# A change to a kernel

A Trainium2 kernel in raw Bass. Each change is traced through the code before it is run; then its result is given, and at the end why.

## The inputs

From the reference program:

~~~python
kernel_name = 'mk_early_fusion_d1_tok_img768_r4_62c36d'
~~~

The reference program's inputs, by name, type and shape:

~~~text
x: float32 [4, 32, 128, 128]
txt: float32 [4, 128, 192]
L0_tok_conv_w: float32 [128, 32, 8, 8]
L0_tok_conv_b: float32 [128]
L0_tok_ln1_g: float32 [2, 128]
L0_tok_ln1_b: float32 [2, 128]
L0_tok_qkv_w: float32 [2, 128, 1536]
L0_tok_out_w: float32 [2, 512, 128]
L0_tok_out_b: float32 [2, 128]
L0_tok_ln2_g: float32 [2, 128]
L0_tok_ln2_b: float32 [2, 128]
L0_tok_ff1_w: float32 [2, 128, 512]
L0_tok_ff1_b: float32 [2, 512]
L0_tok_ff2_w: float32 [2, 512, 128]
L0_tok_ff2_b: float32 [2, 128]
L0_tok_lnf_g: float32 [128]
L0_tok_lnf_b: float32 [128]
L0_tok_head_w: float32 [128, 192]
L0_tok_head_b: float32 [192]
L0_attn_g: float32 [512, 512]
L0_attn_attention_mask: float32 [1, 512]
L0_attn_Wq: float32 [192, 192]
L0_attn_bq: float32 [192]
L0_attn_Wv: float32 [192, 192]
L0_attn_bv: float32 [192]
L0_ffn_norm_scale: float32 [192]
L0_ffn_gate_w: float32 [16, 192]
L0_ffn_gate_b: float32 [16]
L0_ffn_mlp1_w: float32 [16, 768, 192]
L0_ffn_mlp1_b: float32 [16, 768]
L0_ffn_mlp2_w: float32 [16, 192, 384]
L0_ffn_mlp2_b: float32 [16, 192]
~~~

## The kernel

This version passes the check below. Parts that the changes do not touch are left out, as marked.

~~~python
import concourse.bass as bass
from concourse import mybir
from contextlib import ExitStack
import math
P = 128
NB, NPIX, D, KT = 4, 256, 128, 16
NT_IMG = NB * NPIX // P
LAYERS, INNER, HD, MLP = 2, 512, 64, 512
NPAIR = INNER // P
C, NH, DH = 192, 12, 16
NT = 12
KEYB = 12
QS = 1536
CB = C - P
QG = 4
QW = QS // QG
STK = 52
STKW = 64
ROW2 = 64
E, TOPK, FF = 16, 4, 384
BUCKET = QS + P
BIAS_BANK = (3, 4, 5, 0, 1, 2)
SPARE = E * BUCKET
MT = (TOPK * QS - E) // P + E
NSPARE = MT - TOPK * NT
COMB = C + CB
TOKEN = COMB + E
RW = TOKEN + 1
NW = 4
W1C = 2 * FF + FF
HROW = P // 2
DUMP = NT * P
LANE = [("conv", 0)]
# ... lines 34 to 36 left out
FIRST_LANE = LANE + [("S0", 0), ("S1", 0), ("S2", 0)]
TEXT_LANE = [("N", 0), ("PT", 0), ("PP", 0)]
CLOSE = [("PT", 0, 0), ("PP", 0, None), ("D2", 1, 3), ("H", 0, 1), ("T", LAYERS, 2), ("PP", 0, 0), ("T", LAYERS, 3),
         ("PT", 0, 1), ("H", 0, 2), ("H", 0, 3), ("S0", 0, 0), ("PP", 0, 1), ("PT", 0, 2), ("PT", 0, 3),
         ("S1", 0, 0), ("S2", 0, 0), ("PP", 0, 2), ("PP", 0, 3)]
def schedule():
    lanes = [(len(LANE) - 5 + i, TEXT_LANE, None, (6 * i + 2, 6 * i + 5)) for i in range(2)]
    lanes += [(b, LANE if b else FIRST_LANE, b, (3 * b, 3 * b + 1)) for b in range(NB)]
    order = [(*lane[slot - start], b, tiles) for slot in range(len(LANE) + NB - 1)
             for start, lane, b, tiles in lanes if 0 <= slot - start < len(lane)]
    order[1:3] = [order[2], order[1]]
    names = [job[:3] for job in order]
    begin = names.index(("PP", 0, None), names.index(("PP", 0, None)) + 1)
    named = dict(zip(names[begin:], order[begin:]))
    order[begin:] = [named[name] for name in CLOSE]
    return order
NORMS = ("conv", "C", "D2", "H", "N")
ACC_JOBS = {"conv": 2, "A": 2, "K": 1, "C": 2, "D2": 2, "H": 2}
ACT_JOBS = {"T": 1, "A": 2, "D1": 2, "PT": 1, "PP": 2}
TOK_ACC, TOK_ACT = [sum(_jobs.get(_s, 0) for _s, *_ in schedule()) for _jobs in (ACC_JOBS, ACT_JOBS)]
def fusion_kernel(nc, patches, conv_w, cols, rows, qkv_w, out_w, ff1_w, ff2_w, head_w, txt,
                  wqv_a, wqv_b, gate_a, gate_b, nscale, w1_a, w1_b, w2, b2, out, xs):
    f32, f16, i32, u32 = mybir.dt.float32, mybir.dt.float16, mybir.dt.int32, mybir.dt.uint32
    ALU, ACT, AX = mybir.AluOpType, mybir.ActivationFunctionType, mybir.AxisListType
    ctx = ExitStack()
    with ctx:
        def sb(name, shape, dt=f32):
            return ctx.enter_context(nc.sbuf_tensor(name, shape, dt))
        def sem(name):
            return ctx.enter_context(nc.semaphore(name))
        ps = ctx.enter_context(nc.psum_tensor("ps", [P, 8 * 512], f32))
        def bank(i):
            return ps[:, i * 512:(i + 1) * 512]
        big = sb("big", [P, E * 2 * 768 + E * 3 * C])
        at = [0]
        def carve(n):
            at[0] += n
            return big[:, at[0] - n:at[0]]
# ... lines 75 to 96 left out
        xt = [carve(RW) for _ in range(NW)]
# ... lines 98 to 124 left out
        over = mid[:, 128:128 + E * NT].rearrange("p (e t) -> p e t", e=E)
# ... lines 126 to 130 left out
        w_all = mid[:, 6720:6720 + MT]
# ... lines 132 to 134 left out
        glu = [mid[:, 896 + i * FF:1280 + i * FF] for i in range(2)]
        lin = [mid[:, 1664 + i * FF:2048 + i * FF] for i in range(2)]
        sig = [mid[:, 2432 + i * FF:2816 + i * FF] for i in range(2)]
        prod = [mid[:, 3200 + i * FF:3584 + i * FF] for i in range(2)]
        actv = [mid[:, 3968 + i * FF:4352 + i * FF] for i in range(2)]
        yt = [mid[:, 5504 + i * C:5696 + i * C] for i in range(NW)]
        v_dram = nc.dram_tensor("v_dram", (QS, C), f32, kind="Internal").ap()
        w1_cat = nc.dram_tensor("w1_cat", (E * P, W1C), f32, kind="Internal").ap()
        odd_sum = nc.dram_tensor("odd_sum", (DUMP + P, C), f32, kind="Internal").ap()
# ... lines 144 to 176 left out
        headw_sb = o_nrm[:]
        ej_i, row_i, exrow_i = [o_nrm[0:1, MT * i:MT * (i + 1)].bitcast(i32) for i in range(3)]
        ln = sb("ln", [P, C])
        headb_sb = ln[:]
# ... lines 181 to 238 left out
        xT_ready = sem("xT_ready")
        h_done, glu_ready, lin_ready, sig_ready = sem("h_done"), sem("glu_ready"), sem("lin_ready"), sem("sig_ready")
        prod_ready, actv_ready = sem("prod_ready"), sem("actv_ready")
        y_psum, y_sb = sem("y_psum"), sem("y_sb")
        y_ready2, y_out = sem("y_ready2"), [sem("y_out0"), sem("y_out1")]
        zero_sums, sums_joined = sem("zero_sums"), sem("sums_joined")
        gd_ready, wexp_ready, token_ready = sem("gd_ready"), sem("wexp_ready"), sem("token_ready")
        combT_psum, combT_ready = sem("combT_psum"), sem("combT_ready")
        bias_psum, bias_added = sem("bias_psum"), sem("bias_added")
        out_init, plan_consts = sem("out_init"), sem("plan_consts")
        NCONST = 17
        def head_base(n):
            return 4 * n - 6 if not isinstance(n, int) or n >= 2 else 1
        def held_wait(eng, s, value):
            if not isinstance(value, int):
                value = eng.snap(value)
                eng.wait_ge(consts_ready, NCONST)
            eng.wait_ge(s, value)
        class Chain:
            def __init__(self, eng, s):
                self.eng, self.sem, self.base, self.n = eng, s, 0, 0
            def __call__(self, ins, held=False):
                self.n += 1
                ins.then_inc(self.sem, 1)
                (held_wait if held else type(self.eng).wait_ge)(self.eng, self.sem, self.base + self.n)
            def rebase(self, base):
                self.base, self.n = base, 0
        DVE_STEPS = 23
        POOL_STEPS = 2
        block = ctx.enter_context(nc.Block())
        @block.sync
        def _(sp):
# ... lines 271 to 298 left out
            def stacks(n, par):
                sp.wait_ge(stack_ready, n + 1)
                if n >= 2:
                    sp.wait_ge(scores_ready, (n - 1) * KEYB)
                sp.dma_start_transpose(out=keysT[par].rearrange("c (h n) -> c h n", n=P), in_=key_flat).then_inc(stack_in, 16)
                sp.dma_start_transpose(out=qrysT[par][:, 0:8 * P].rearrange("c (j n) -> c j n", n=P),
                                       in_=qry_flat).then_inc(stack_in, 16)
# ... lines 306 to 342 left out
            sp.wait_ge(w1_joined, 16 * 6)
            sp.wait_ge(plan_ready, 1)
            def load_weights(j, q):
                if not isinstance(j, int) or j >= NW:
                    sp.wait_ge(h_done, j * 2 - (2 * NW - 2))
                row = sp.value_load(exrow_i[0:1, bass.ds(j, 1)], min_val=0, max_val=(E - 1) * P)
                sp.dma_start(w1_tile[q], w1_cat[bass.ds(row, P), :]).then_inc(w1_in[q], 16)
            def load_rows(j, q):
                if not isinstance(j, int) or j >= NW:
                    sp.wait_ge(x_read, j - (NW - 1))
                    sp.wait_ge(x_copied, j - (NW - 1))
                row = sp.value_load(row_i[0:1, bass.ds(j, 1)], min_val=0, max_val=SPARE + (NSPARE - 1) * P)
                sp.dma_start(xt[q], xs[bass.ds(row, P), :]).then_inc(x_in[q], 16)
            load_weights(0, 0)
            for k in range(2):
                sp.wait_ge(rows_out[k], 16 * (TOPK * NT // 2 + 1))
            for j in range(NW):
                load_rows(j, j)
                if j + 1 < NW:
                    load_weights(j + 1, j + 1)
            with sp.Fori(1, MT // NW) as i:
                for q in range(NW):
                    load_rows(i * NW + q, q)
                    load_weights(i * NW + q, q)
            for j in range(MT // NW * NW, MT):
                load_rows(j, j % NW)
                load_weights(j, j % NW)
        @block.gpsimd
        def _(pool):
            step = Chain(pool, pool_step)
            nc.gpsimd.memset(ident[:], 0.0).then_inc(consts_ready, 1)
            nc.gpsimd.memset(ones[:], 1.0).then_inc(consts_ready, 1)
            nc.gpsimd.memset(ones16[:], 1.0).then_inc(consts_ready, 1)
            pool.wait_ge(consts_ready, 3)
            nc.gpsimd.affine_select(out=ident[:], in_=ident[:], compare_op=ALU.not_equal, fill=1.0, base=0,
                                    pattern=[[-1, P]], channel_multiplier=1).then_inc(consts_ready, 1)
            nc.gpsimd.affine_select(out=tri[:], in_=ones16[:], compare_op=ALU.is_gt, fill=0.0, base=0,
                                    pattern=[[1, P]], channel_multiplier=-1).then_inc(consts_ready, 1)
            nc.gpsimd.memset(zero_rows[:], 0.0).then_inc(consts_ready, 1)
            nc.gpsimd.memset(phalf[:], 0.5).then_inc(consts_ready, 1)
            nc.gpsimd.memset(nhalf[:], -0.5).then_inc(consts_ready, 1)
            nc.gpsimd.memset(mid[:, 2048:4096], 0.0).then_inc(consts_ready, 1)
            nc.gpsimd.memset(seen[:], 0.0).then_inc(consts_ready, 1)
            nc.gpsimd.memset(euler[:], math.e).then_inc(consts_ready, 1)
            for dst, pat, per_partition in ((iota_e, [[1, E]], 0), (bucket0, [[BUCKET, E]], 0), (token_no, [[P, NT]], 1)):
                nc.gpsimd.iota(dst[:], pattern=pat, base=0, channel_multiplier=per_partition,
                               allow_small_or_imprecise_dtypes=True).then_inc(consts_ready, 1)
            for i, dst in enumerate((*hnT[0], tT)):
                pool.wait_ge(consts_ready, NCONST - 3 + i)
                nc.gpsimd.memset(dst[CB:CB + 1, P:2 * P], 1.0).then_inc(consts_ready, 1)
            pool.wait_ge(consts_ready, NCONST)
            step(nc.gpsimd.iota(zero_rows[:, TOKEN:RW].bitcast(u32), pattern=[[0, 1]], base=DUMP, channel_multiplier=1))
            for k in range(2):
                pool.dma_start(out[DUMP + k * CB:DUMP + (k + 1) * CB, :],
                               zero_rows[k * CB:(k + 1) * CB, 0:C]).then_inc(rows_out[k], 16)
            t_norm, before_attention = {}, [True] * NB
            pool.wait_ge(rows_in, 16)
            def ln_rstd(i, n):
                pool.wait_ge(mv_ready, i + 1)
                v, m, r = vps[i % 2], mv[i % 2], rstd[i % 2]
                step(nc.gpsimd.tensor_scalar(v[:, 0:n], m[:, 0:n, 1], 1e-5, None, ALU.add))
                nc.gpsimd.tensor_tensor(r[:, 0:n], v[:, 0:n], nhalf[:, 0:n], ALU.pow).then_inc(rstd_ready, 1)
            def norm_root(n):
                pool.wait_ge(ss_ready, n + 1)
                nc.gpsimd.tensor_tensor(nrm[:], ss[:], phalf[:, 0:NH], ALU.pow).then_inc(nrm_ready, 1)
            norms, qs, jobs = 0, 0, 0
            for stage, l, b, tiles in schedule():
# ... lines 410 to 427 left out
                if stage == "T" and l < LAYERS:
                    pool.wait_ge(y_ready, t_norm[b])
                    off = D * (1 + l) if before_attention[b] else D * (3 + l)
                    before_attention[b] = not before_attention[b]
                    x = x_res[:, 2 * b:2 * b + 2, :]
                    nc.gpsimd.tensor_tensor(x, x, rows_sb[:, off:off + D].unsqueeze(1).broadcast_to([P, 2, D]),
                                            ALU.add).then_inc(xbias_ready, 1)
                if stage == "Q":
                    for t in (2 * b, 2 * b + 1):
# ... lines 437 to 439 left out
                        nc.gpsimd.tensor_tensor(v, v, qrec[:, t, :].unsqueeze(2).broadcast_to([P, 8, HD]),
                                                ALU.mult).then_inc(qnorm_ready, 1)
                if stage in NORMS:
                    ln_rstd(norms, 2)
# ... lines 444 to 450 left out
            def head_v(n, r):
                nc.gpsimd.tensor_copy(vhead[r][:, :, 0:DH], v_perm[:, :, bass.ds(n * DH, DH)]).then_inc(vhead_ready, 1)
            def route(r):
                pool.wait_ge(onrm_ready, r + 1)
                hr = h_res[:, bass.ds(r, 1), :].rearrange("p a c -> p (a c)")
                nc.gpsimd.tensor_tensor(hr, hr, o_nrm[:], ALU.add).then_inc(h_ready, 1)
            def route2(r):
                held_wait(pool, lmv_ready, r + 1)
                step(nc.gpsimd.tensor_scalar(vps[0][:, 0:1], mv[0][:, 0, 1:2], 1e-5, None, ALU.add))
                nc.gpsimd.tensor_tensor(rstd[0][:, 0:1], vps[0][:, 0:1], nhalf[:, 0:1], ALU.pow).then_inc(lrstd_ready, 1)
                held_wait(pool, ms_ready, r + 1)
                step(nc.gpsimd.tensor_scalar(mse[:], ms[:], 1.0 / C, 1e-5, ALU.mult, ALU.add))
                nc.gpsimd.tensor_tensor(rms[:], mse[:], nhalf[:, 0:1], ALU.pow).then_inc(rms_ready, 1)
            def base_add(r):
                hr = h_res[:, bass.ds(r, 1), :].rearrange("p a c -> p (a c)")
                nc.gpsimd.tensor_tensor(hr, hr, ln[:], ALU.add).then_inc(base_ready, 1)
            def weights(r):
                held_wait(pool, gd_ready, r + 1)
                nc.gpsimd.tensor_tensor(wexp[:], euler[:], gd[:], ALU.pow).then_inc(wexp_ready, 1)
            def scatter(r, par):
                held_wait(pool, slots_ready, r + 1)
                for k in range(TOPK):
                    nc.gpsimd.indirect_dma_start(
                        xs[:, :], bass.IndirectOffsetOnAxis(ap=slot_u[par][:, k:k + 1], axis=0),
                        t_row[par][:], None).then_inc(rows_out[par], 16)
            def pool_head(n, par, old=True, prep2=True):
                pool.wait_ge(oacc_ready, n)
                head_v(n + 1, 1 - par)
                if old:
                    weights(n - 2)
                if prep2:
                    norm_root(n + 2)
                route(n - 1)
                route2(n - 1)
                base_add(n - 1)
                if old:
                    scatter(n - 2, par)
            pool.wait_ge(v_in, 16 * NB)
            head_v(0, 0)
            pool.wait_ge(buckets_zero, 16 * E)
            head_v(1, 1)
            norm_root(2)
            pool_head(1, 1, old=False)
            before = step.n
            with pool.Fori(0, 4) as i:
                for p in (0, 1):
                    step.rebase(i * (2 * POOL_STEPS) + (before + POOL_STEPS * p))
                    pool_head(i * 2 + (2 + p), p)
                    assert step.n == POOL_STEPS, step.n
            step.rebase(before + 8 * POOL_STEPS)
            pool_head(NT - 2, 0, prep2=False)
            nc.gpsimd.iota(edges, pattern=[[P, NT]], base=0, channel_multiplier=0,
                           allow_small_or_imprecise_dtypes=True).then_inc(plan_consts, 1)
            route(NT - 2)
            weights(NT - 3)
            route2(NT - 2)
            base_add(NT - 2)
            scatter(NT - 3, 1)
            weights(NT - 2)
            route(NT - 1)
            route2(NT - 1)
            scatter(NT - 2, 0)
            weights(NT - 1)
            base_add(NT - 1)
            scatter(NT - 1, 1)
            def expert(j, r, before=None):
                if before is not None:
                    pool.wait_ge(y_out[r], before)
                pool.wait_ge(sig_ready, j + 1)
                pool.wait_ge(prod_ready, j + 1)
                if not isinstance(j, int) or j >= 2:
                    pool.wait_ge(y_psum, j - 1)
                nc.gpsimd.tensor_tensor(actv[r], prod[r], sig[r], ALU.mult).then_inc(actv_ready, 1)
            def add_rows(j, q, before):
                r = q % 2
                if before is not None:
                    pool.wait_ge(y_out[r], before)
                held_wait(pool, y_ready2, j + 1)
                nc.gpsimd.indirect_dma_start(
                    sums[r], bass.IndirectOffsetOnAxis(ap=tok_idx[q], axis=0), yt[q], None,
                    compute_op=ALU.add).then_inc(y_out[r], 16)
            expert(0, 0)
            expert(1, 1)
            expert(2, 0)
            pool.wait_ge(out_init, 16)
            add_rows(0, 0, None)
            expert(3, 1)
            pool.wait_ge(zero_sums, 16)
            add_rows(1, 1, None)
            expert(4, 0)
            add_rows(2, 2, 16)
            expert(5, 1)
            add_rows(3, 3, 16)
            with pool.Fori(1, MT // NW) as i:
                for q in range(NW):
                    expert(i * NW + (q + 2), q % 2, i * 32 + q // 2 * 16)
                    add_rows(i * NW + q, q, None)
            expert(MT - 1, 0)
            for j in range(MT // NW * NW, MT):
                add_rows(j, j % NW, j // 2 * 16)
            pool.wait_ge(y_out[0], 16 * (MT // 2 + 1))
            pool.wait_ge(y_out[1], 16 * (MT // 2))
            pool.dma_start(out[0:DUMP, :].rearrange("(a b) c -> a (b c)", b=6),
                           odd_sum[0:DUMP, :].rearrange("(a b) c -> a (b c)", b=6),
                           max_dma_last_dim=4608, accum_op=ALU.add).then_inc(sums_joined, 16)
            pool.wait_ge(sums_joined, 16)
        @block.tensor
        def _(pe):
            acc, acts, kts = [0], [0], [0]
            def acc_job():
                if acc[0] >= 2:
                    pe.wait_ge(acc_taken, acc[0] - 1)
                acc[0] += 1
                return bank((acc[0] - 1) % 2)
            def act_job():
                if acts[0] >= 2:
                    pe.wait_ge(act_taken, acts[0] - 1)
                acts[0] += 1
                return bank(2 + (acts[0] - 1) % 2)
            b7 = bank(7)
            pe.wait_ge(consts_ready, NCONST)
            trks, trqs, ctxws = 0, 0, 0
            norms, qs, pts = 0, 0, 0
            norm_of, t_job, kt_of, v_job, trk_of, trq_of, ctx_job, ctxw_of, hid_job, pt_of, half_of = ({} for _ in range(11))
            for stage, l, b, tiles in schedule():
                mine = (2 * b, 2 * b + 1) if b is not None else ()
                if stage == "conv" and b < 2:
                    tile = [acc_job()[:, 0:D] for s in range(2)]
                    for k in range(KT):
                        if k * 4 % KT == 0:
                            pe.wait_ge(convw_in[k * 4 // KT], 16)
                            pe.wait_ge((patch0_in, patch1_in)[b][k * 4 // KT], 16)
                        for s in range(2):
# ... lines 584 to 723 left out
            SETS = [ps[:, 0:QS], ps[:, QS:2 * QS]]
            oacc = bank(6)
            def scores(n_par, kb, s):
                if s is not None:
                    pe.wait_ge(probs_ready, s)
                for c, row, q0 in ((0, 0, 0), (2, ROW2, 256), (1, 0, 512)):
                    last = nc.tensor.matmul(SETS[kb % 2][:, c * 512:(c + 1) * 512],
                                            keysT[n_par][row:row + STK, kb * P:(kb + 1) * P],
                                            qrysT[n_par][row:row + STK, q0:q0 + 512], start=True, stop=True,
                                            tile_position=(row, 0))
                last.then_inc(scores_ready, 1)
            def weighted(n, par, kb):
                if kb == 0:
                    pe.wait_ge(vhead_ready, n + 1)
                    pe.wait_ge(oacc_ready, n)
                pe.wait_ge(probs_ready, n * KEYB + (kb + 1))
                for g in range(QG):
                    last = nc.tensor.matmul(oacc[32 * g:32 * g + 32, 0:QW], vhead[par][:, kb, :],
                                            probs[kb % 4][:, g * QW:(g + 1) * QW], start=(kb == 0),
                                            stop=(kb == KEYB - 1), tile_position=(0, 32 * g))
                last.then_inc(probs_used, 1)
            def out_transpose(r, job):
                pe.wait_ge(tr_taken, job)
                pe.wait_ge(oacc_ready, r + 1)
                for c in range(3):
                    last = nc.tensor.transpose(b7[:, c * P:(c + 1) * P], o_acc[:, c * P:(c + 1) * P], ident[:])
                last.then_inc(tr_ready, 1)
            def t_transpose(r, par, job):
                pe.wait_ge(tr_taken, job)
                pe.wait_ge(t_ready, r + 1)
                nc.tensor.transpose(b7[:, 0:P], t_row[par][:, 0:P], ident[:])
                nc.tensor.transpose(b7[0:CB, P:2 * P], t_row[par][:, P:C], ident[:]).then_inc(tr_ready, 1)
            def logits(job):
                pe.wait_ge(tr_taken, job)
                nc.tensor.matmul(b7[:, 0:E], tT[:, 0:P], gatea_sb[:], start=True, stop=False)
                nc.tensor.matmul(b7[:, 0:E], tT[0:CB + 1, P:2 * P], gateb_sb[:], start=False, stop=True).then_inc(tr_ready, 1)
            def ranks(r, job):
                pe.wait_ge(tr_taken, job)
                pe.wait_ge(mask_ready, r + 1)
                nc.tensor.matmul(b7[:, 0:E], tri[:], mask[:], start=True, stop=False)
                nc.tensor.matmul(b7[:, 0:E], ones16[:], seen[:], start=False, stop=True).then_inc(tr_ready, 1)
            def counts(job):
                pe.wait_ge(tr_taken, job)
                pe.wait_ge(slots_ready, NT)
                nc.tensor.matmul(b7[:, 0:E], ones16[:], seen[:], start=True, stop=True).then_inc(tr_ready, 1)
# ... lines 769 to 771 left out
                def ahead(kb):
                    if kb < KEYB:
                        scores(par, kb, n * KEYB + (kb - 1))
                    elif not last:
                        scores(1 - par, kb - KEYB, n * KEYB + (kb - 1))
# ... lines 777 to 811 left out
            pe_head(1, 1, old=False)
            with pe.Fori(0, 4) as i:
                for p in (0, 1):
                    pe_head(i * 2 + (2 + p), p)
# ... lines 816 to 823 left out
            def weighted_bias(pair):
                for s in range(2):
                    t = 2 * pair + s
                    last = nc.tensor.matmul(bank(BIAS_BANK[pair])[:, s * C:s * C + C], combT[:, t * P:(t + 1) * P], b2_sb,
                                            start=True, stop=True)
                last.then_inc(bias_psum, 1)
# ... lines 830 to 854 left out
            def x_transpose(j, q, n_loaded):
                pe.wait_ge(x_in[q], n_loaded)
                o = bank(7 * (q % 2))
                nc.tensor.transpose(o[:, 0:P], xt[q][:, 0:P], ident[:])
                nc.tensor.transpose(o[:, P:2 * P], xt[q][:, P:2 * P], ident[:]).then_inc(x_read, 1)
            def mlp1(j, q, n_loaded, narrow_first=False):
                r = q % 2
                pe.wait_ge(xT_ready, j + 1)
                pe.wait_ge(w1_in[q], n_loaded)
                if not isinstance(j, int) or j >= 2:
                    pe.wait_ge(lin_ready, j - 1)
                banks = [bank(1 + 2 * half + r) for half in range(2)]
                def wide(begins, ends):
                    for half in range(2):
                        for c in range(3):
                            last = nc.tensor.matmul(banks[half][:, c * P:(c + 1) * P],
                                                    w1_t[q][:, half * FF + c * P:half * FF + (c + 1) * P], xtT[r][:, 0:P],
                                                    start=begins and c == 0, stop=ends and c == 2)
                        if ends:
                            last.then_inc(h_done, 1)
                def narrow(begins, ends):
                    for c in range(3):
                        for half in range(2):
                            rows_ = slice(HROW * half, HROW * half + CB)
                            last = nc.tensor.matmul(banks[half][:, c * P:(c + 1) * P], w1_h[q][rows_, c * P:(c + 1) * P],
                                                    xtT[r][rows_, P:2 * P], start=begins and c == 0, stop=ends and c == 2,
                                                    tile_position=(HROW * half, 0))
                            if ends and c == 2:
                                last.then_inc(h_done, 1)
# ... lines 884 to 889 left out
            def mlp2(j, r):
                ex = pe.value_load(ej_i[0:1, bass.ds(j, 1)], min_val=0, max_val=E - 1)
                pe.wait_ge(actv_ready, j + 1)
                if not isinstance(j, int) or j >= 2:
                    pe.wait_ge(y_sb, j - 1)
                for c in range(3):
                    last = nc.tensor.matmul(bank(5 + r)[:, 0:C], actv[r][:, c * P:(c + 1) * P],
                                            w2_sb[:, bass.ds((ex * 3 + c) * C, C)], start=(c == 0), stop=(c == 2))
                last.then_inc(y_psum, 1)
            def two_tiles(j, q, loaded):
                mlp1(j, q, loaded + 16)
                mlp1(j + 1, q + 1, loaded + 16, narrow_first=True)
                x_transpose(j + 2, (q + 2) % NW, loaded + 16 * ((q + 2) // NW + 1))
                if not isinstance(j, int) or j + 3 < MT:
                    x_transpose(j + 3, (q + 3) % NW, loaded + 16 * ((q + 3) // NW + 1))
            x_transpose(0, 0, 16)
# ... lines 906 to 909 left out
            mlp2(1, 1)
            with pe.Fori(1, MT // NW) as i:
                for q in (0, 2):
                    two_tiles(i * NW + q, q, i * 16)
                    mlp2(i * NW + (q - 2), 0)
                    mlp2(i * NW + (q - 1), 1)
            two_tiles(MT - 3, 0, MT // NW * 16)
            mlp2(MT - 5, 0)
            mlp1(MT - 1, 2, MT // NW * 16 + 16)
            for j in range(MT - 4, MT):
                mlp2(j, j % 2)
        @block.scalar
        def _(act):
            acts = [0]
            def act_job():
                acts[0] += 1
                act.wait_ge(act_ready, acts[0])
                return bank(2 + (acts[0] - 1) % 2)
            act.wait_ge(cols_in, 16)
            kts, trks, acc, pts, half = 0, 0, 0, 0, {}
            for stage, l, b, tiles in schedule():
                if stage == "T":
# ... lines 932 to 934 left out
                    src = act_job()
                    nc.scalar.activation(yT[:, b * NPIX:(b + 1) * NPIX], src[:, 0:NPIX], ACT.Identity,
                                         bias=cols_sb[:, o:o + 1], scale=cols_sb[:, g:g + 1]).then_inc(act_taken, 1)
                if stage == "A":
                    for hp in range(2):
                        act.wait_ge(kmax_ready, kts + 1)
                        for s in range(2):
                            h = 2 * hp + s
# ... lines 943 to 946 left out
                    for t in (2 * b, 2 * b + 1):
                        src = act_job()
                        nc.scalar.activation(v_tok[t], src, ACT.Identity).then_inc(act_taken, 1)
                    for s in range(2):
                        act.wait_ge(acc_taken, acc + s + 1)
                        nc.scalar.activation(q_tok[2 * b + s], q_tok[2 * b + s], ACT.Exp).then_inc(qexp_ready, 1)
                if stage == "B":
                    for t in (2 * b, 2 * b + 1):
                        trks += 1
                        act.wait_ge(trk_ready, trks)
                        nc.scalar.activation(k_tok[:, t, :], bank(7), ACT.Identity).then_inc(trk_taken, 1)
                if stage == "D1":
                    for hp in range(2):
# ... lines 960 to 965 left out
                if stage == "PT":
                    src = act_job().rearrange("p (s n) -> p s n", s=2)
                    both = hnT_both[pts % 2]
                    pts += 1
                    nc.scalar.activation(both[:, :, 0:P], src[:, :, 0:P], ACT.Identity)
                    nc.scalar.activation(both[0:CB, :, P:2 * P], src[0:CB, :, P:2 * P], ACT.Identity).then_inc(act_taken, 1)
                if stage == "PP":
                    for t in tiles:
                        src = act_job()
                        nc.scalar.activation(qv[:, t, :], src[:, 0:2 * C], ACT.Identity).then_inc(act_taken, 1)
                acc += ACC_JOBS.get(stage, 0)
            SETS = [ps[:, 0:QS], ps[:, QS:2 * QS]]
            def act_head(n):
                for kb in range(KEYB):
                    act.wait_ge(scores_ready, n * KEYB + (kb + 1))
                    if not isinstance(n, int) or n * KEYB + kb >= 4:
                        act.wait_ge(probs_used, n * KEYB + kb - 3)
                    nc.scalar.activation(probs[kb % 4], SETS[kb % 2], ACT.Exp, scale=0.5).then_inc(probs_ready, 1)
                    if kb == 1 and not (isinstance(n, int) and n == 0):
                        sums_copy(n)
            def sums_copy(n):
                act.wait_ge(probs_used, n * KEYB)
                nc.scalar.activation(o_acc[:], bank(6)[:, 0:QW], ACT.Identity).then_inc(oacc_ready, 1)
            act_head(0)
            with act.Fori(1, NT) as i:
                act_head(i)
            sums_copy(NT)
            for i, cols_ in enumerate((slice(0, (NT - 2) * P), slice((NT - 2) * P, NT * P))):
                act.wait_ge(combT_psum, i + 1)
                nc.scalar.activation(combT[:, cols_], ps[0:E, cols_], ACT.Identity).then_inc(combT_ready, 1)
            act.wait_ge(plan_ready, 1)
            def x_copy(j, q):
                ex = act.value_load(ej_i[0:1, bass.ds(j, 1)], min_val=0, max_val=E - 1)
                act.wait_ge(x_read, j + 1)
                o = bank(7 * (q % 2))
                nc.scalar.activation(xtT[q % 2], o[:, 0:2 * P], ACT.Identity).then_inc(xT_ready, 1)
                nc.scalar.activation(w_all[:, bass.ds(j, 1)], xt[q][:, bass.ds(ex + COMB, 1)], ACT.Identity)
                nc.scalar.activation(tok_all[:, bass.ds(j, 1)], xt[q][:, TOKEN:RW].bitcast(u32),
                                     ACT.Identity).then_inc(x_copied, 1)
            def sigmoid(j, r):
                act.wait_ge(glu_ready, j + 1)
                nc.scalar.activation(sig[r], glu[r], ACT.Sigmoid, scale=1.702).then_inc(sig_ready, 1)
            def y_tile(j, q, before=None):
                held_wait(act, x_copied, j + 1)
                if before is not None:
                    act.wait_ge(y_out[q % 2], before)
                act.wait_ge(y_psum, j + 1)
                nc.scalar.activation(yt[q], bank(5 + q % 2)[:, 0:C], ACT.Identity, scale=w_all[:, bass.ds(j, 1)]).then_inc(y_sb, 1)
                nc.scalar.activation(tok_idx[q], tok_all[:, bass.ds(j, 1)], ACT.Identity).then_inc(y_ready2, 1)
            def two_tiles(j, q):
                sigmoid(j, 0)
                x_copy(j + 2, (q + 2) % NW)
                if not isinstance(j, int) or j + 3 < MT:
                    x_copy(j + 3, (q + 3) % NW)
                sigmoid(j + 1, 1)
            x_copy(0, 0)
            x_copy(1, 1)
            two_tiles(0, 0)
            act.wait_ge(bias_added, NT // 2)
            act.dma_start(out[0:DUMP, :].rearrange("(t p) c -> p t c", p=P), h_res[:]).then_inc(out_init, 16)
            for j in (2, 4, 6):
                two_tiles(j, j % NW)
                for t in (j - 2, j - 1):
                    y_tile(t, t % NW, 16 * (t // 2 - 1) if t >= NW else None)
            with act.Fori(2, MT // NW) as i:
                for q in (0, 2):
                    two_tiles(i * NW + q, q)
                    for k in (2, 1):
                        y_tile(i * NW + (q - k), (q - k) % NW, i * 32 + (q * 8 - 32))
            two_tiles(MT - 3, 0)
            for t in (MT - 5, MT - 4):
                y_tile(t, t % NW, 16 * (t // 2 - 1))
            sigmoid(MT - 1, 0)
            for t in (MT - 3, MT - 2, MT - 1):
                y_tile(t, t % NW, 16 * (t // 2 - 1))
        @block.vector
        def _(dve):
            step = Chain(dve, dve_step)
            acc, lns = [0], [0]
            def acc_job():
                acc[0] += 1
                dve.wait_ge(acc_ready, acc[0])
                return bank((acc[0] - 1) % 2)
            def norm_stats2(srcs):
                st, m = stat[lns[0] % 2], mv[lns[0] % 2]
                for s, x in enumerate(srcs):
                    step(nc.vector.bn_stats(st[:, s, :], x))
                for s in range(2):
                    last = nc.vector.bn_aggr(m[:, s, :], st[:, s, :])
                last.then_inc(mv_ready, 1)
                lns[0] += 1
            def norm_apply(i, srcs, dsts):
                m, r = mv[i % 2], rstd[i % 2]
                dve.wait_ge(rstd_ready, i + 1)
                dve.wait_ge(mv_ready, i + 1)
                for s, (x, y) in enumerate(zip(srcs, dsts)):
                    last = nc.vector.tensor_scalar(y, x, m[:, s, 0:1], r[:, s:s + 1], ALU.subtract, ALU.mult)
                last.then_inc(y_ready, 1)
            def image_rows(x, b):
                return [x[:, 2 * b + s, :] for s in range(2)]
            def image_norm(b):
                norm_stats2(image_rows(x_res, b))
                norm_apply(lns[0] - 1, image_rows(x_res, b), image_rows(x_nrm, b))
            def head_norm(count, tiles):
                if count >= 2:
                    dve.wait_ge(act_ready, pt_jobs[count - 2])
                norm_apply(head_lns[count], [h_res[:, t, :] for t in tiles], h_nrm[count % 2])
            b7 = bank(7)
            b7h = bank(7).bitcast(f16)
            def heads(ap):
                return ap.rearrange("p (h d) -> p h d", h=NH)
            def per_head(ap):
                return ap.unsqueeze(2).broadcast_to([P, NH, DH])
            def pairs(ap):
                return ap.rearrange("p (j i) c -> p i j c", i=2)
            def halves(ap):
                return ap.rearrange("p (i j) c -> p i j c", i=2)
            def prep_squares(n):
                qh = qv[:, bass.ds(n, 1), 0:C].rearrange("p a c -> p (a c)")
                step(nc.vector.tensor_tensor(sq[:], qh, qh, ALU.mult))
                nc.vector.reduce_sum(ss[:], heads(sq[:]), AX.X).then_inc(ss_ready, 1)
            def prep(n):
                qh = qv[:, bass.ds(n, 1), 0:C].rearrange("p a c -> p (a c)")
                dve.wait_ge(nrm_ready, n + 1)
                step(nc.vector.tensor_scalar(nrmc[:], nrm[:], 1e-12, None, ALU.max))
                step(nc.vector.reciprocal(rn[:], nrmc[:]))
                step(nc.vector.tensor_tensor(heads(qn[:]), heads(qh), per_head(rn[:]), ALU.mult))
                if not isinstance(n, int) or n:
                    dve.wait_ge(stack_in, n * 32)
                nc.vector.tensor_copy(key_tok[:, :, 0:16], heads(qn[:]))
                step(nc.vector.tensor_tensor(sq[:], qn[:], qn[:], ALU.mult))
                nc.vector.tensor_tensor(key_tok[:, :, 32:48], heads(qn[:]), key_tok[:, :, 0:16], ALU.subtract)
                step(nc.vector.reduce_sum(aa[:], heads(sq[:]), AX.X))
# ... lines 1099 to 1110 left out
            for stage, l, b, tiles in schedule():
                mine = (2 * b, 2 * b + 1) if b is not None else ()
                if stage == "conv":
                    for t in mine:
# ... lines 1115 to 1121 left out
                if stage == "A":
                    for hp in range(2):
                        kts += 1
                        dve.wait_ge(kt_ready, kts)
                        nc.vector.tensor_reduce(knmax[:, 2 * hp:2 * hp + 2, b],
                                                bank(4 + (kts - 1) % 2).rearrange("p (h n) -> p h n", h=2), AX.X, ALU.max,
                                                negate=True).then_inc(kmax_ready, 1)
                    kt_of[b] = kts
# ... lines 1130 to 1147 left out
                if stage == "K":
# ... lines 1149 to 1152 left out
                    step(nc.vector.reciprocal(krec[:, :, b:b + 1], ksum[:, :, b:b + 1]))
                    step(nc.vector.tensor_scalar(krec8[:, :, b:b + 1], krec[:, :, b:b + 1], HD ** -0.5, None, ALU.mult))
                if stage == "W":
                    ctxws += 1
                    dve.wait_ge(ctxw_ready, ctxws)
                    nc.vector.tensor_tensor(ctx_w[:, b, :, :], bank(7).rearrange("p (h n) -> p h n", h=NPAIR),
                                            krec8[:, :, b:b + 1].broadcast_to([P, NPAIR, D]),
                                            ALU.mult).then_inc(ctxw_taken, 1)
                if stage in ("C", "D2"):
                    dve.wait_ge(xbias_ready, bias_of[b])
# ... lines 1163 to 1179 left out
                if stage in ("H", "N"):
                    norm_stats2([h_res[:, t, :] for t in tiles])
                    head_lns.append(lns[0] - 1)
                    if stage == "N" or b == 0:
                        head_norm(len(head_lns) - 1, tiles)
                    if (stage, b) == ("H", 1):
# ... lines 1186 to 1210 left out
            def output(r, job):
                dve.wait_ge(tr_ready, job + 1)
                src = b7[:, 0:QW].rearrange("p (c g d) -> p c g d", c=3, g=QG)
                step(nc.vector.reciprocal(o_rec[:].unsqueeze(3), src[:, :, :, 16:17]))
                dst = o_nrm[:].rearrange("p (g c d) -> p c g d", g=QG, c=3)
                nc.vector.tensor_tensor(dst, src[:, :, :, 0:DH], o_rec[:].unsqueeze(3).broadcast_to([P, 3, QG, DH]),
                                        ALU.mult).then_inc(onrm_ready, 1)
                nc.vector.tensor_copy(bank_mark[:], ones[:, 0:1]).then_inc(tr_taken, 1)
            def norm_stats(r, par):
                hr = h_res[:, bass.ds(r, 1), :].rearrange("p a c -> p (a c)")
                dve.wait_ge(h_ready, r + 1)
                step(nc.vector.bn_stats(stat[0][:, 0, :], hr))
                nc.vector.memset(bank_mark[:], 0.0)
                nc.vector.bn_aggr(mv[0][:, 0, :], stat[0][:, 0, :]).then_inc(lmv_ready, 1)
            def norm_square(r, par):
                hr = h_res[:, bass.ds(r, 1), :].rearrange("p a c -> p (a c)")
                dve.wait_ge(lrstd_ready, r + 1)
                dve.wait_ge(lmv_ready, r + 1)
                step(nc.vector.tensor_scalar(ln[:], hr, mv[0][:, 0, 0:1], rstd[0][:, 0:1], ALU.subtract, ALU.mult))
                step(nc.vector.tensor_tensor(sq[:], ln[:], ln[:], ALU.mult))
                nc.vector.reduce_sum(ms[:], sq[:], AX.X).then_inc(ms_ready, 1)
            def norm_rows(r, par, half):
                row = t_row[par]
                dve.wait_ge(rms_ready, r + 1)
                dve.wait_ge(rows_out[par], half * (16 * TOPK) + 16)
                nc.vector.scalar_tensor_tensor(row[:, 0:C], ln[:], rms[:], nscale_sb[:], ALU.mult,
                                               ALU.mult).then_inc(t_ready, 1)
                nc.vector.scalar_tensor_tensor(row[:, C:C + CB], ln[:, P:C], rms[:], nscale_sb[:, P:C], ALU.mult, ALU.mult)
                nc.vector.tensor_copy(row[:, TOKEN:RW].bitcast(u32), token_no[:, bass.ds(r, 1)])
            def tT_copy(job):
                dve.wait_ge(tr_ready, job + 1)
                nc.vector.tensor_copy(tT[:, 0:P], b7[:, 0:P])
                nc.vector.tensor_copy(tT[0:CB, P:2 * P], b7[0:CB, P:2 * P]).then_inc(tr_taken, 1)
            def choose(r, job):
                dve.wait_ge(tr_ready, job + 1)
                nc.vector.tensor_copy(logit[:], b7[:, 0:E]).then_inc(tr_taken, 1)
                held_wait(dve, tr_taken, job + 1)
                step(nc.vector.max(top8[:], logit[:]))
                nc.vector.tensor_scalar(gd[:], top8[:, 0:TOPK], top8[:, 0:1], None, ALU.subtract).then_inc(gd_ready, 1)
                step(nc.vector.max_index(top_i[:], top8[:], logit[:]))
                step(nc.vector.tensor_copy(top_f[:], top_i[:, 0:TOPK]))
                step(nc.vector.tensor_tensor(onehot[:], iota_e[:].unsqueeze(1).broadcast_to([P, TOPK, E]),
                                             top_f[:].unsqueeze(2).broadcast_to([P, TOPK, E]), ALU.is_equal))
                with nc.allow_low_precision(reason="a sum of zeros and ones"):
                    nc.vector.reduce_sum(mask[:], onehot[:].rearrange("p k e -> p e k"), AX.X).then_inc(mask_ready, 1)
            def place(r, par, job):
                dve.wait_ge(tr_ready, job + 1)
                nc.vector.tensor_tensor(slot_e[:], b7[:, 0:E], bucket0[:], ALU.add).then_inc(tr_taken, 1)
                dve.wait_ge(tr_taken, job + 1)
                step(nc.vector.tensor_tensor(slot_oh[:], onehot[:], slot_e[:].unsqueeze(1).broadcast_to([P, TOPK, E]), ALU.mult))
                step(nc.vector.tensor_tensor(seen[:], seen[:], mask[:], ALU.add))
                step(nc.vector.reduce_sum(slot_f[:], slot_oh[:], AX.X))
                nc.vector.tensor_copy(slot_u[par][:], slot_f[:]).then_inc(slots_ready, 1)
            def weigh(r, par):
                comb = comb_all[:, bass.ds(r, 1), :].rearrange("p a e -> p (a e)")
                dve.wait_ge(wexp_ready, r + 1)
                nc.vector.tensor_tensor(slot_oh[:], onehot[:], wexp[:].unsqueeze(2).broadcast_to([P, TOPK, E]), ALU.mult)
                step(nc.vector.reduce_sum(wsum[:], wexp[:], AX.X))
                nc.vector.reduce_sum(slot_e[:], slot_oh[:].rearrange("p k e -> p e k"), AX.X)
                step(nc.vector.reciprocal(wrec[:], wsum[:]))
                nc.vector.tensor_scalar(t_row[par][:, COMB:TOKEN], slot_e[:], wrec[:], None, ALU.mult)
                step(nc.vector.tensor_scalar(comb, slot_e[:], wrec[:], None, ALU.mult))
            def dve_head(n, par, half, old=True, prep2=True):
                base = head_base(n)
# ... lines 1275 to 1290 left out
            dve_head(1, 1, 0, old=False)
            before = step.n
            with dve.Fori(0, 4) as i:
                for p in (0, 1):
                    step.rebase(i * (2 * DVE_STEPS) + (before + DVE_STEPS * p))
                    dve_head(i * 2 + (2 + p), p, i + p)
                    assert step.n == DVE_STEPS, step.n
            step.rebase(before + 8 * DVE_STEPS)
            dve_head(NT - 2, 0, (NT - 3) // 2, prep2=False)
            base = head_base(NT - 1)
# ... lines 1301 to 1327 left out
                                         edges.unsqueeze(1).broadcast_to([P, E, NT]), ALU.is_gt))
            step(nc.vector.reduce_sum(tiles_e, over, AX.X))
            step(nc.vector.tensor_tensor_scan(ends, ones[:, 0:E], tiles_e, 0.0, ALU.mult, ALU.add))
            step(nc.vector.tensor_scalar(done_e, ends, token_no[:, 0:1], None, ALU.is_le))
            step(nc.vector.reduce_sum(ej, done_e, AX.X))
            step(nc.vector.tensor_tensor(done_t, done_e, tiles_e, ALU.mult))
            step(nc.vector.reduce_sum(sj, done_t, AX.X))
            step(nc.vector.tensor_tensor(tmpj, token_no[:, 0:1], sj, ALU.subtract))
            step(nc.vector.tensor_scalar(rowj, ej, float(BUCKET), None, ALU.mult))
            nc.vector.tensor_scalar(plan_cols[:, 0:1], ej, float(E - 1), None, ALU.min)
            nc.vector.scalar_tensor_tensor(plan_cols[:, 1:2], tmpj, float(P), rowj, ALU.mult,
                                           ALU.add).then_inc(plan_cols_ready, 1)
            dve.wait_ge(tr_ready, base + 6)
            nc.vector.tensor_copy(ej_i, b7[0:1, 0:MT])
            nc.vector.tensor_copy(row_i, b7[0:1, P:P + MT])
            nc.vector.tensor_scalar(exrow_i, b7[0:1, 0:MT], float(P), None, ALU.mult).then_inc(tr_taken, 1)
            dve.wait_ge(tr_taken, base + 6)
            nc.vector.tensor_copy(bank_mark[:], ones[:, 0:1]).then_inc(plan_ready, 1)
            dve.wait_ge(base_ready, NT)
            for t in range(0, NT, 2):
                dve.wait_ge(bias_psum, t // 2 + 1)
                pair = h_res[:, t:t + 2, :].rearrange("p t c -> p (t c)")
                nc.vector.tensor_tensor(pair, pair, bank(BIAS_BANK[t // 2])[:, 0:2 * C], ALU.add).then_inc(bias_added, 1)
            def clip(j, r):
                ex = dve.value_load(ej_i[0:1, bass.ds(j, 1)], min_val=0, max_val=E - 1)
                dve.wait_ge(h_done, j * 2 + 1)
                if not isinstance(j, int) or j >= 2:
                    dve.wait_ge(actv_ready, j - 1)
                for c in range(3):
                    last = nc.vector.tensor_scalar(glu[r][:, c * P:(c + 1) * P], bank(1 + r)[:, c * P:(c + 1) * P],
                                                   b1_cols[:, bass.ds(ex * 6 + c, 1)], 7.0, ALU.add, ALU.min)
                last.then_inc(glu_ready, 1)
                dve.wait_ge(h_done, j * 2 + 2)
                for c in range(3):
                    last = nc.vector.tensor_scalar(lin[r][:, c * P:(c + 1) * P], bank(3 + r)[:, c * P:(c + 1) * P],
                                                   b1_cols[:, bass.ds(ex * 6 + (3 + c), 1)], 8.0, ALU.add, ALU.min)
                last.then_inc(lin_ready, 1)
                dve.wait_ge(lin_ready, j + 1)
                nc.vector.scalar_tensor_tensor(prod[r], lin[r], -6.0, glu[r], ALU.max, ALU.mult).then_inc(prod_ready, 1)
            for j in range(4):
                clip(j, j % 2)
            with dve.Fori(2, MT // 2) as i:
                for r in (0, 1):
                    clip(i * 2 + r, r)
            clip(MT - 1, 0)
def kernel(**inputs):
    import numpy as np
    import concourse.bacc as bacc
    from concourse import mybir
    from concourse.bass_utils import run_bass_kernel_spmd as run
    a = {k.replace("L0_", ""): np.asarray(v) for k, v in inputs.items()}
    cc = np.ascontiguousarray
    def fold(w, k):
        return cc(np.moveaxis(w.reshape((k, 128) + w.shape[1:]), 0, 1))
    x = a["x"].reshape(4, 32, 16, 8, 16, 8).transpose(0, 1, 3, 5, 2, 4)
    w1 = a["ffn_mlp1_w"].reshape(16, 384, 2, 192).transpose(3, 0, 2, 1).reshape(192, 16 * 768)
    b1 = a["ffn_mlp1_b"].reshape(16, 384, 2).transpose(0, 2, 1).reshape(1, 16 * 768)
    wqv = np.concatenate([a["attn_Wq"].T, a["attn_Wv"].T], 1)
    bqv = np.concatenate([a["attn_bq"], a["attn_bv"]])[None]
    arrays = {
        "patches": cc(x.reshape(4, 128, 16, 256)),
        "conv_w": cc(a["tok_conv_w"].reshape(128, 2048).T.reshape(128, 16, 128)),
        "cols": cc(np.concatenate([a["tok_ln1_g"], a["tok_ln1_b"], a["tok_ln2_g"], a["tok_ln2_b"],
                                   a["tok_lnf_g"][None], a["tok_lnf_b"][None],
                                   a["tok_ff1_b"].reshape(8, 128)], 0).T),
        "rows": cc(np.concatenate([a["tok_conv_b"], a["tok_out_b"].ravel(), a["tok_ff2_b"].ravel(),
# ... lines 1394 to 1411 left out
    args = [nc.dram_tensor(n, v.shape, mybir.dt.from_np(v.dtype), kind="ExternalInput").ap() for n, v in arrays.items()]
    f32 = mybir.dt.float32
    out = nc.dram_tensor("out", (DUMP + P, C), f32, kind="ExternalOutput").ap()
    xs = nc.dram_tensor("expert_in", (SPARE + NSPARE * P, RW), f32, kind="Internal").ap()
# ... lines 1416 to 1419 left out
~~~

## The check

Each version is built for the chip and then run in the instruction-level simulator with its race detector on. The run must end, and the outputs must be finite and agree with the reference within bounds. A version can fail by a data race, a semaphore race, a deadlock, NaN or inf, wrong values, a read of memory that it has not written, or a refusal by the build. The simulator fills memory that was never written with NaN and refuses most reads of bytes that still belong to an earlier tile.

## Change 1, to the kernel above

~~~diff
--- before.py
+++ after.py
@@ -367,6 +367,7 @@
             for j in range(MT // NW * NW, MT):
                 load_rows(j, j % NW)
                 load_weights(j, j % NW)
+            sp.wait_ge(sums_joined, 16)
         @block.gpsimd
         def _(pool):
             step = Chain(pool, pool_step)
@@ -513,14 +514,6 @@
             weights(NT - 1)
             base_add(NT - 1)
             scatter(NT - 1, 1)
-            def expert(j, r, before=None):
-                if before is not None:
-                    pool.wait_ge(y_out[r], before)
-                pool.wait_ge(sig_ready, j + 1)
-                pool.wait_ge(prod_ready, j + 1)
-                if not isinstance(j, int) or j >= 2:
-                    pool.wait_ge(y_psum, j - 1)
-                nc.gpsimd.tensor_tensor(actv[r], prod[r], sig[r], ALU.mult).then_inc(actv_ready, 1)
             def add_rows(j, q, before):
                 r = q % 2
                 if before is not None:
@@ -529,23 +522,15 @@
                 nc.gpsimd.indirect_dma_start(
                     sums[r], bass.IndirectOffsetOnAxis(ap=tok_idx[q], axis=0), yt[q], None,
                     compute_op=ALU.add).then_inc(y_out[r], 16)
-            expert(0, 0)
-            expert(1, 1)
-            expert(2, 0)
             pool.wait_ge(out_init, 16)
             add_rows(0, 0, None)
-            expert(3, 1)
             pool.wait_ge(zero_sums, 16)
             add_rows(1, 1, None)
-            expert(4, 0)
             add_rows(2, 2, 16)
-            expert(5, 1)
             add_rows(3, 3, 16)
             with pool.Fori(1, MT // NW) as i:
                 for q in range(NW):
-                    expert(i * NW + (q + 2), q % 2, i * 32 + q // 2 * 16)
                     add_rows(i * NW + q, q, None)
-            expert(MT - 1, 0)
             for j in range(MT // NW * NW, MT):
                 add_rows(j, j % NW, j // 2 * 16)
             pool.wait_ge(y_out[0], 16 * (MT // 2 + 1))
@@ -553,7 +538,6 @@
             pool.dma_start(out[0:DUMP, :].rearrange("(a b) c -> a (b c)", b=6),
                            odd_sum[0:DUMP, :].rearrange("(a b) c -> a (b c)", b=6),
                            max_dma_last_dim=4608, accum_op=ALU.add).then_inc(sums_joined, 16)
-            pool.wait_ge(sums_joined, 16)
         @block.tensor
         def _(pe):
             acc, acts, kts = [0], [0], [0]
@@ -999,12 +983,15 @@
                 act.wait_ge(x_read, j + 1)
                 o = bank(7 * (q % 2))
                 nc.scalar.activation(xtT[q % 2], o[:, 0:2 * P], ACT.Identity).then_inc(xT_ready, 1)
-                nc.scalar.activation(w_all[:, bass.ds(j, 1)], xt[q][:, bass.ds(ex + COMB, 1)], ACT.Identity)
+                nc.scalar.activation(w_all[:, bass.ds(j, 1)], xt[q][:, bass.ds(ex + COMB, 1)], ACT.Identity,
+                                     scale=1.0 / 1.702)
                 nc.scalar.activation(tok_all[:, bass.ds(j, 1)], xt[q][:, TOKEN:RW].bitcast(u32),
                                      ACT.Identity).then_inc(x_copied, 1)
-            def sigmoid(j, r):
+            def swish(j, r):
                 act.wait_ge(glu_ready, j + 1)
-                nc.scalar.activation(sig[r], glu[r], ACT.Sigmoid, scale=1.702).then_inc(sig_ready, 1)
+                if not isinstance(j, int) or j >= 2:
+                    act.wait_ge(actv_ready, j - 1)
+                nc.scalar.activation(sig[r], glu[r], ACT.Silu, scale=1.702).then_inc(sig_ready, 1)
             def y_tile(j, q, before=None):
                 held_wait(act, x_copied, j + 1)
                 if before is not None:
@@ -1013,11 +1000,11 @@
                 nc.scalar.activation(yt[q], bank(5 + q % 2)[:, 0:C], ACT.Identity, scale=w_all[:, bass.ds(j, 1)]).then_inc(y_sb, 1)
                 nc.scalar.activation(tok_idx[q], tok_all[:, bass.ds(j, 1)], ACT.Identity).then_inc(y_ready2, 1)
             def two_tiles(j, q):
-                sigmoid(j, 0)
+                swish(j, 0)
                 x_copy(j + 2, (q + 2) % NW)
                 if not isinstance(j, int) or j + 3 < MT:
                     x_copy(j + 3, (q + 3) % NW)
-                sigmoid(j + 1, 1)
+                swish(j + 1, 1)
             x_copy(0, 0)
             x_copy(1, 1)
             two_tiles(0, 0)
@@ -1031,11 +1018,11 @@
                 for q in (0, 2):
                     two_tiles(i * NW + q, q)
                     for k in (2, 1):
-                        y_tile(i * NW + (q - k), (q - k) % NW, i * 32 + (q * 8 - 32))
+                        y_tile(i * NW + (q - k), (q - k) % NW, i * 32 + (q * 8 - 16))
             two_tiles(MT - 3, 0)
             for t in (MT - 5, MT - 4):
                 y_tile(t, t % NW, 16 * (t // 2 - 1))
-            sigmoid(MT - 1, 0)
+            swish(MT - 1, 0)
             for t in (MT - 3, MT - 2, MT - 1):
                 y_tile(t, t % NW, 16 * (t // 2 - 1))
         @block.vector
@@ -1352,7 +1339,7 @@
                 ex = dve.value_load(ej_i[0:1, bass.ds(j, 1)], min_val=0, max_val=E - 1)
                 dve.wait_ge(h_done, j * 2 + 1)
                 if not isinstance(j, int) or j >= 2:
-                    dve.wait_ge(actv_ready, j - 1)
+                    dve.wait_ge(sig_ready, j - 1)
                 for c in range(3):
                     last = nc.vector.tensor_scalar(glu[r][:, c * P:(c + 1) * P], bank(1 + r)[:, c * P:(c + 1) * P],
                                                    b1_cols[:, bass.ds(ex * 6 + c, 1)], 7.0, ALU.add, ALU.min)
@@ -1363,7 +1350,10 @@
                                                    b1_cols[:, bass.ds(ex * 6 + (3 + c), 1)], 8.0, ALU.add, ALU.min)
                 last.then_inc(lin_ready, 1)
                 dve.wait_ge(lin_ready, j + 1)
-                nc.vector.scalar_tensor_tensor(prod[r], lin[r], -6.0, glu[r], ALU.max, ALU.mult).then_inc(prod_ready, 1)
+                dve.wait_ge(sig_ready, j + 1)
+                if not isinstance(j, int) or j >= 2:
+                    dve.wait_ge(y_psum, j - 1)
+                nc.vector.scalar_tensor_tensor(actv[r], lin[r], -6.0, sig[r], ALU.max, ALU.mult).then_inc(actv_ready, 1)
             for j in range(4):
                 clip(j, j % 2)
             with dve.Fori(2, MT // 2) as i:
~~~

### Trace

**Step 1. The diff, hunk by hunk.**
- `sync`: a last `sp.wait_ge(sums_joined, 16)` is added.
- `gpsimd`: `expert` and all its calls go, and with them the waits on `sig_ready`, `prod_ready`, `y_psum`, and on `y_out[r]` through its `before`.
- `gpsimd`: the final wait on `sums_joined` goes.
- `scalar`, `x_copy`: `w_all` is scaled by 1/1.702.
- `scalar`: `sigmoid` becomes `swish`, with `ACT.Silu` into `sig[r]` and a wait `actv_ready >= j - 1` for j >= 2.
- `scalar`, the Fori's `y_tile`: the `y_out` value changes from `i*32 + (q*8-32)` to `i*32 + (q*8-16)`.
- `vector`, `clip`: the `glu` reuse wait becomes `sig_ready >= j - 1`.
- `vector`: the last instruction writes `actv[r]` from `lin[r]` and `sig[r]`, after waits on `sig_ready` and `y_psum`, and increments `actv_ready`.

**Step 2. Constants.** MT = (4*1536-16)//128 + 16 = 47 + 16 = 63. MT//NW = 15, MT//2 = 31. Tiles 60, 61 and 62 form the tail. Even tiles increment `y_out[0]`, odd tiles `y_out[1]`, by 16 each.

**Step 3. Arithmetic.** Silu(1.702 g) = 1.702 g · sigmoid(1.702 g). The new `actv` is max(lin, -6) times that, so 1.702 times the old `prod * sig`. `mlp2` is linear, and `y_tile` scales by `w_all`, now divided by 1.702. The factors cancel. The b2 term comes through `combT` and `h_res`, which use `comb`, not `w_all`. `Silu` is a listed ScalarE function, and the DVE operands are plain slices of `mid` in SBUF. Values hold.

**Step 4. Is each reused buffer protected?**
- `sig[r]`: swish(2) overwrites what clip(0)'s last instruction reads; `act.wait_ge(actv_ready, 1)` closes it.
- `glu[r]`: clip(2) overwrites what swish(0) reads; `dve.wait_ge(sig_ready, 1)` closes it.
- `actv[r]`: clip(2) overwrites what mlp2(0) reads; `dve.wait_ge(y_psum, 1)` closes it.
- `lin[r]`: clip(2) overwrites what clip(0)'s last instruction reads, both on DVE. Between them clip(1) passes `dve.wait_ge(lin_ready, 2)`, whose increment is carried by an instruction behind that read on a strict FIFO engine. Ordered.

**Step 5. Can the new waits form a cycle?** clip(1) needs swish(1), which sits behind x_copy(2) and x_copy(3). Those need x_transpose(2) and (3), which sit behind mlp1(0) and mlp1(1); for j < 2 these take no `lin_ready` wait. clip(2) needs mlp2(0), which needs `actv_ready` 1 and, ahead of it on PE, mlp1(3)'s `lin_ready >= 2`, raised in clip(1). mlp2(2) needs `y_sb >= 1` from y_tile(0), behind swish(3), which needs clip(3)'s `glu_ready`, behind clip(2). clip(2) needs only `sig_ready` 3 and `y_psum` 1. No cycle appears. In the middle, y_tile(t) waits for the scatter of t-2, which needs only y_tile(t-2), issued earlier on ACT. The last trips go through too: clip(62) needs swish(62), which follows y_tile(59), and y_tile(59) needs mlp2(59).

**Step 6. What did `expert`'s `before` hold?** In the old loop `expert(i*NW + (q+2), q % 2, i*32 + q//2*16)` preceded `add_rows(i*NW + q, q, None)`. For tile 4 (i=1, q=0) it waited `y_out[0] >= 32`: scatters 0 and 2 complete. For tile 58 (i=14, q=2) it waited 448 + 16 = 464, so all even tiles through 56. Every accumulating scatter into `sums[r]` was thus issued after the previous one of its parity had landed. `add_rows` in the loop still passes `None`, so no wait on `y_out` remains there, only `y_ready2 >= j + 1` and the `consts_ready` wait of `held_wait`.

**Step 7. Does ACT carry the order instead, in the middle?** For i=2, q=0, k=2: t=6, value 64 - 16 = 48, so scatters 0, 2 and 4 done. For i=7, q=2, k=1: t=57-28=29, value 224 + 0 = 224 on `y_out[1]`, 14 odd tiles through 27. `y_ready2` follows this wait on ACT, so Pool issues scatter t only after t-2 has landed. The order is transitive for t = 6 up to i=14, q=2, k=1: t=57. The raised value does this job there.

**Step 8. And outside ACT's Fori?** Pool's Fori starts at tile 4, but ACT's starts producing at tile 6. Tiles 4 and 5 come from `y_tile(t, t % NW, 16 * (t // 2 - 1) if t >= NW else None)`, with value 16*(2-1) = 16. That proves scatter 0 complete, not scatter 2. Pool then runs:
- `add_rows(2, 2, 16)`: waits `y_out[0] >= 16`, issues scatter 2;
- `add_rows(3, 3, 16)`: waits `y_out[1] >= 16`, issues scatter 3;
- `add_rows(4, 0, None)`: waits `y_ready2 >= 5`, issues scatter 4.

Could another wait mean `y_out[0] >= 32`? Printed waits on it before scatter 4 are 16 (Pool) and 16 (ACT); the next is 48, by y_tile(6), after y_tile(4). SP, PE and DVE have none in this phase. Scatters 2 and 4 both go to `sums[0]` with `compute_op=ALU.add` and nothing orders them. Tiles 3 and 5 do the same on `sums[1]`.

**Step 9. Does the shared Pool queue save it?** The Trainium skill's DMA page states that two DMAs through the same engine or queue are not ordered, and that an accumulate beside another access of the same bytes must wait for the earlier DMA's semaphore. A token has four experts, so two tiles of different experts may name the same row; at least the destination tensor is the same. The queue does not order them.

**Step 10. The tail.** y_tile(58) and (59) wait 16*(29-1) = 448, through tiles 54 and 55. Scatters 58 and 59 are issued with `None` in Pool's last trip, unordered against 56 and 57. y_tile(60) then waits 464 on `y_out[0]`, which increments of 56 and 58 together can meet early: a secondary semaphore hazard. `add_rows(60, 0, 480)` has its own full wait.

**Step 11. The end.** SP waits for `sums_joined`, so the last DMA is still awaited. Lines hidden in `mlp1` and `pe_head` do not bear on `y_out` in the printed waits.

**Step 12. Forecast.** Arithmetic, buffer reuse and progress hold. The earliest fault expected is the unordered pair of accumulating scatters 2 and 4 into `sums[0]`, with 3 and 5 beside it, from a missing order that no timing restores. The semaphore hazard at 464 comes far later. A data race is the likely report.

Verdict before the run: it fails with a data race (chance of passing: 14 in 100).

### Result

The version failed with a data race.

~~~text
RaceCondition: Single-core race (core 0)
READ(out) without proper synchronization with prior op WRITE(out) that updates y_out0 to 464, but this READ only waited on y_out0 >= 448. Both are SDMA packets (numbered per (queue, engine) ring, over the whole run, in the order their producers registered them): prior is packet #106 on SWDGE queue 0 (qPoolDynamic) engine 0; current is packet #108 on SWDGE queue 0 (qPoolDynamic) engine 0: same ring (engine 0), but no packet from #106 up to (not including) #108 carries DMB, and a bit on the later packet itself orders nothing before it. Remedy: DMB on the earlier packet (or one between them) if t [cut]
Prior Instruction I-1105 :  PL DMACopy out=[dt.float32@out_set:[[192, 1664], [1, 192]]] in=[dt.float32@mid_set+5504:[[9216, 128], [1, 192]], dt.uint32@mid_set+6848:[[9216, 128], [1, 1]], R[Pool_last_index_1103]] queue=qPoolDynamic mode=Copy oob_is_err=True cce_op=AluOpType.add single_packet=False ant_dge_precooked=False  update:S[y_out0]+=16
Current Instruction I-1119 :  PL DMACopy out=[dt.float32@out_set:[[192, 1664], [1, 192]]] in=[dt.float32@mid_set+5888:[[9216, 128], [1, 192]], dt.uint32@mid_set+6850:[[9216, 128], [1, 1]], R[Pool_last_index_1117]] queue=qPoolDynamic mode=Copy oob_is_err=True cce_op=AluOpType.add single_packet=False ant_dge_precooked=False  update:S[y_out0]+=16
~~~

## Trying a fix

Step 10 found it: I-1105 (offset 5504, `yt[0]`) is scatter 56, raising `y_out0` to 464; I-1119 (5888, `yt[2]`) is scatter 58, covered only to 448. The remedy text is cut. Pool's loop needs its own wait, which also mends step 8's pairs.

~~~diff
--- before.py
+++ after.py
@@ -531,5 +531,5 @@
             with pool.Fori(1, MT // NW) as i:
                 for q in range(NW):
-                    add_rows(i * NW + q, q, None)
+                    add_rows(i * NW + q, q, i * 32 + q // 2 * 16)
             for j in range(MT // NW * NW, MT):
                 add_rows(j, j % NW, j // 2 * 16)
~~~

For tile t the new value is 16*(t//2), so scatters 4 to 59 each wait for all earlier ones of their parity; 58 waits for 464. No cycle arises, since each earlier scatter is already issued on Pool. The 464 wait of `y_tile(60)` becomes safe, because 58's increments follow 56's. The removed `expert` used the same expression, so the build should take it. A later fault hidden by this one remains the main risk. Chance of passing: 88 in 100.

The patched version passed the check.

The pass confirms that the patched line, alone, clears the report and uncovers no other failure; the patched version was not run on a chip. It cures the fault and keeps the whole change. "Pool's loop needs its own wait" is too strong: raised waits in ACT's straight-line `y_tile` calls could give the order too. ACT's `q * 8 - 16` stays tighter than `yt` reuse needs; `- 32` would serve there, though no run tested that together with the patch.

## Why change 1 failed

Before the change, Pool's own wait in `expert`, passed before each loop `add_rows`, held a scatter back until the previous one of its parity had landed.

The deciding rule is the Trainium skill's DMA page: an accumulate reads its destination and writes it later, so it must wait for the earlier one's semaphore. On one ring a later read is not ordered after an earlier write. Different experts' tiles can name the same token row, so a chip could lose additions (not run).

The trace in hindsight. The forecast of a data race was right. Step 6 found the lost `before` wait and step 10 the reported place.

Step 12's "The earliest fault expected is the unordered pair of accumulating scatters 2 and 4" was not borne out as the report. By the printed waits that pair is unordered too, 16 against the needed 32; the message does not say why it was not named.

Step 5 places `mlp1(3)` ahead of `mlp2(0)`, which rests on left-out lines.

Step 10's second hazard, at 464 for tile 60, is gone from the patched version: scatter 58 is issued only after 464, so its increments follow those that the wait counts.

To carry over. When a step is removed from or moved off a queue that issues accumulating DMAs, list the completion waits it carried and compute, for the first and last tiles of each engine's loops as well, whether another wait still proves that the earlier DMA writes to the same bytes have landed.
